# A change to a kernel

A Trainium2 kernel in Tile for eight cores. Each change is traced through the code before it is run; then its result is given, and at the end why.

## The inputs

From the reference program:

~~~python
kernel_name = 'mk_vit_tower_d1_tok_img768_r4_a41bc5'
~~~

The reference program's inputs, by name, type and shape, before any split over the cores:

~~~text
x: bfloat16 [16, 3, 96, 96]
L0_tok_conv_w: bfloat16 [192, 3, 16, 16]
L0_tok_conv_b: bfloat16 [192]
L0_tok_pos_table: bfloat16 [1024, 192]
L0_attn_w_in: bfloat16 [576, 192]
L0_attn_w_out: bfloat16 [192, 192]
L0_ffn_Wg: bfloat16 [128, 192]
L0_ffn_e_bias: bfloat16 [128]
L0_ffn_W_gate_up: bfloat16 [128, 192, 928]
L0_ffn_W_down: bfloat16 [128, 464, 192]
L0_ffn_Wsg: bfloat16 [192, 928]
L0_ffn_Wsu: bfloat16 [192, 928]
L0_ffn_Wsd: bfloat16 [928, 192]
~~~

## The kernel

This version passes the check below. Parts that the changes do not touch are left out, as marked.

~~~python
import contextlib
import numpy as np
import ml_dtypes
import concourse.bass as bass
from concourse import mybir
F32 = mybir.dt.float32
BF = mybir.dt.bfloat16
I32 = mybir.dt.int32
ALU = mybir.AluOpType
ACT = mybir.ActivationFunctionType
AX = mybir.AxisListType
ALL8 = ("core_a", "core_b", "hbm")
MAGIC = 12582912.0
NT = 6
CH = 96
T = 72
# ... lines 17 to 19 left out
def _consts():
    bf = ml_dtypes.bfloat16
    ca = np.eye(128, dtype=np.float32)
    cb = np.zeros((128, 560), np.float32)
    cb[:, 0:128] = np.triu(np.ones((128, 128)), 0)
    cb[:, 128:256] = 1.0
    for r in range(8):
        cb[r, 256 + 16 * r:256 + 16 * r + 16] = 1.0
    cb[:, 384:480] = np.arange(1, 97)[None, :]
    cb[:, 480] = np.arange(128)
    for h in range(6):
        cb[16 * h:16 * h + 16, 481 + h] = 1.0
    for img in range(2):
        for a in range(6):
            for b in range(6):
                row = ((a // 3) * 2 + b // 3) * 9 + (a % 3) * 3 + b % 3
                cb[row, 488 + img * 36 + a * 6 + b] = 1.0
    cb[36, 488:560] = 1.0
    jt = np.zeros((8, 128, NT), np.float32)
    for p in range(8):
        jt[p] = (p + 1 + 8 * np.arange(NT))[None, :]
    return ca.astype(bf), cb.astype(bf), jt
def kernel(tc, ins, outs):
# ... lines 43 to 45 left out
    cb_d = nc.inline_tensor(cb_np, name="cst_b")
    jt_d = nc.inline_tensor(jt_np, name="cst_j")
    V, S, P, G, Q = nc.vector, nc.scalar, nc.tensor, nc.gpsimd, nc.sync
    with contextlib.ExitStack() as es:
        sb = es.enter_context(tc.sbuf_pool(name="sb", bufs=1))
        ev1 = sb.tile([1, 8, 4], F32, name="ev1")
        ev2 = sb.tile([1, 8], F32, name="ev2")
        ev3 = sb.tile([1, 8], F32, name="ev3")
        ev4 = sb.tile([1, 8], F32, name="ev4")
        ev5 = sb.tile([1, 8], F32, name="ev5")
        ev6 = sb.tile([96, 8, 12], F32, name="ev6")
        ev7 = sb.tile([96, 8, 4], F32, name="ev7")
        x2all = sb.tile([128, 5, 192], BF, name="x2all")
# ... lines 59 to 65 stand in the diff
        xs = sb.tile([48, 12, 96], BF, name="xs")
        def load_x(eng, b, c):
            eng.dma_start(out=xs[16 * c:16 * c + 16, 6 * b:6 * b + 6, :], in_=x[b, c].rearrange("(f k) w -> k f w", k=16))
        pos = sb.tile([37, 192], BF, name="pos")
        def load_pos(eng, k, k2):
# ... lines 71 to 77 stand in the diff
        V.memset(wz[:], 0.0)
        cw = sb.tile([96, 2, 768], BF, name="cw")
        ca = sb.tile([128, 128], BF, name="ca")
        cb = sb.tile([128, 560], BF, name="cb")
        win = sb.tile([96, 6, 192], BF, name="win")
# ... lines 83 to 103 stand in the diff
        Q.dma_start(out=ebias[:], in_=ins["L0_ffn_e_bias"].rearrange("(o c) -> o c", o=1).broadcast_to([T, 128]))
        jcol = sb.tile([128, NT], F32, name="jcol")
        pid = Q.partition_id()
        Q.dma_start(out=jcol[:], in_=jt_d[bass.ds(pid, 1)].rearrange("o p j -> (o p) j"))
        wsg = sb.tile([96, 2, 928], BF, name="wsg")
        Q.dma_start(out=wsg[:], in_=ins["L0_ffn_Wsg"].rearrange("(k p) f -> p k f", k=2))
        wsu = sb.tile([96, 2, 928], BF, name="wsu")
        Q.dma_start(out=wsu[:], in_=ins["L0_ffn_Wsu"].rearrange("(k p) f -> p k f", k=2))
        wsd = sb.tile([116, 4, 384], BF, name="wsd")
        Q.dma_start(out=wsd[:], in_=ins["L0_ffn_Wsd"].rearrange("(a p b) f -> p a (b f)", a=4, b=2))
        cc = es.enter_context(tc.collective(
            replica_groups=[list(range(8))],
            shared_outs=[ev1[:], ev2[:], ev3[:], ev4[:], ev5[:], ev6[:], ev7[:], x2all[:], wpall[:], wwall[:], rcv[:], fin[:]], sems=12))
        sems = list(cc.sems)
        def xchg(k, out, in_, **kw):
            inc = cc.remote_dma_broadcast_einops(out, in_, remote_sem=sems[k], **kw)
            return lambda: cc.wait_inc(sems[k], inc, acquire=[out])
        idb = ca[:]
        tri = cb[:, 0:128]
        oneb = cb[:, 128:256]
        rind = cb[0:8, 256:384]
        slot = cb[:, 384:480]
        iotae = cb[:, 480:481]
        pos2 = cb[0:37, 488:560]
        onef = sb.tile([1, 128], F32, name="onef")
        V.memset(onef[:], 1.0 / 127.0)
        o127 = sb.tile([1, 128], F32, name="o127")
        V.memset(o127[:], 127.0)
        on2 = sb.tile([2, 128], F32, name="on2")
        V.memset(on2[:], 1.0)
        mag = sb.tile([128, 1], F32, name="mag")
        V.memset(mag[:], MAGIC)
        n1024 = sb.tile([128, 1], F32, name="n1024")
        V.memset(n1024[:], -1024.0)
# ... lines 138 to 145 stand in the diff
        V.memset(apad[:], 0.0)
        VM = sb.tile([128, 4, 384], BF, name="VM")
        V.memset(VM[:], 0.0)
        st1 = sb.tile([128, 4], F32, name="st1")
        V.memset(st1[:], 1e-8)
        st3 = sb.tile([128, 1], F32, name="st3")
        V.memset(st3[:], 3.0e38)
        x2b = sb.tile([TP, 192], BF, name="x2b")
        V.memset(x2b[:], 0.0)
        wp_ = sb.tile([128, 82], BF, name="wp_")
        V.memset(wp_[:], -1024.0)
        ww_ = sb.tile([128, 80], BF, name="ww_")
        V.memset(ww_[:], 0.0)
        oneT = sb.tile([128, T], F32, name="oneT")
        V.memset(oneT[:], 1.0)
# ... lines 161 to 163 left out
        G.tensor_copy(out=idft[:], in_=ca[:])
        idf = idft[:]
        hmt = sb.tile([96, 6], F32, name="hmt")
        G.tensor_copy(out=hmt[:], in_=cb[0:96, 481:487])
        hmm = sb.tile([96, 6], F32, name="hmm")
        G.tensor_scalar(out=hmm[:], in0=cb[0:96, 481:487], scalar1=-MAGIC, scalar2=None, op0=ALU.mult)
        nmag = sb.tile([128, 1], F32, name="nmag")
        G.memset(nmag[:], -MAGIC)
        with tc.psum_pool(name="psA", bufs=1) as ps:
            def ptile(shape, dt=F32, tag="tp", bufs=3):
                return ps.tile(shape, dt, tag=tag, bufs=bufs, name=tag)
            wps = ptile([128, 512], F32, "ht", 1)
            def heat(n, cols=256):
                for _ in range(n):
                    P.matmul(wps[:, 0:cols], lhsT=wz[:, 0:128], rhs=wz[:, 0:cols], start=True, stop=True)
            heat(6, 512)
            def colred(st, n, op, name):
                tp = ptile([n, 128], F32, "st", 2)
                P.transpose(tp[:], st, idf)
# ... lines 183 to 185 left out
            def bcred(row, mul, f, op, name):
                o = ptile([128, 8 * f], F32, "st", 2)
                P.matmul(o[:], lhsT=mul[:], rhs=row, start=True, stop=True)
                g = sb.tile([128, f], F32, name=name)
                V.tensor_reduce(out=g[:], in_=o[:].rearrange("p (r f) -> p f r", r=8), op=op, axis=AX.X)
                return g
            def recip(a, n, name):
                r = sb.tile([128, n], F32, name=name)
                V.reciprocal(out=r[:], in_=a)
                return r
# ... lines 196 to 202 stand in the diff
                for kk in range(4):
                    for t in range(2):
                        P.transpose(tp[:, kk, t * 96:t * 96 + 96], cwp[:, g4 * 4 + kk, t, :], idb[0:96, 0:96])
                (S.copy if g4 % 2 else V.tensor_copy)(out=cT[:, g4 * 4:g4 * 4 + 4, :], in_=tp[:])
            xsf = xs[:].rearrange("p r w -> p (r w)")
            hps = ptile([T, 192], F32, "mm", 2)
            for k in range(16):
                P.matmul(hps[:], lhsT=xsf[:, k::16], rhs=cT[:, k, :], start=(k == 0), stop=False)
            P.matmul(hps[:], lhsT=pos2, rhs=pos[:], start=False, stop=True)
            wmx = sb.tile([96, 2], F32, name="wmx")
            V.tensor_reduce(out=wmx[:, 0:1], in_=win[:].rearrange("p a b -> p (a b)"), op=ALU.max, axis=AX.X, apply_absolute_value=True)
            V.tensor_reduce(out=wmx[:, 1:2], in_=wout[:].rearrange("p a b -> p (a b)"), op=ALU.max, axis=AX.X, apply_absolute_value=True)
# ... lines 215 to 223 stand in the diff
                mv = sb.tile([T, 2], F32, name=nm + "mv")
                V.bn_aggr(out=mv[:], in_=st[:])
# ... lines 226 to 231 stand in the diff
            for c in range(2):
                tp = ptile([96, 6, 96], BF)
# ... lines 234 to 239 stand in the diff
            wm2 = sb.tile([2, 1], F32, name="wm2")
            V.tensor_reduce(out=wm2[:], in_=tpw2[:], op=ALU.max, axis=AX.X)
            V.bn_aggr(out=mv_ln[:], in_=st_ln[:])
# ... lines 243 to 249 stand in the diff
            V.tensor_scalar(out=sw[:], in0=wb[:], scalar1=1e-8, scalar2=1.0 / 127.0, op0=ALU.max, op1=ALU.mult)
            isw = recip(sw[:], 2, "isw")
            wq = sb.tile([96, 2, 576], F32, name="wq")
            wT = sb.tile([96, 2, 576], F32, name="wT")
            for c in range(2):
                S.activation(out=wq[:, c].rearrange("k (p t) -> k t p", t=6), in_=wtp[c][:], func=ACT.Identity, scale=isw[0:96, 0:1], bias=mag[0:96, :])
# ... lines 256 to 264 stand in the diff
            V.tensor_scalar(out=wT[:, 0], in0=wq[:, 0], scalar1=MAGIC, scalar2=None, op0=ALU.subtract)
            xT = sb.tile([96, 2, T], F32, name="xT")
            V.tensor_copy(out=xT[:], in_=tpx[:])
            V.tensor_scalar(out=wT[:, 1], in0=wq[:, 1], scalar1=MAGIC, scalar2=None, op0=ALU.subtract)
            r4 = recip(w4[:], 1, "r4")
            V.tensor_scalar(out=r4[:], in0=r4[:], scalar1=1e-8, scalar2=None, op0=ALU.mult)
            woq = sb.tile([96, 2, 192], F32, name="woq")
            woT = sb.tile([96, 2, 192], BF, name="woT")
            tpo = ptile([96, 2, 2, 96], BF)
            for c in range(2):
# ... lines 275 to 280 stand in the diff
                for c in range(2):
                    P.matmul(qk[:, t, :], lhsT=wT[:, c, t * 96:t * 96 + 96], rhs=xT[:, c, :], start=(c == 0), stop=(c == 1))
            V.tensor_reduce(out=st1[0:96, 3:4], in_=xT[:].rearrange("p a b -> p (a b)"), op=ALU.max, axis=AX.X, apply_absolute_value=True)
            V.tensor_reduce(out=st1[0:96, 0:3], in_=qk[:].rearrange("p (g t) n -> p g (t n)", g=3), op=ALU.max, axis=AX.X, apply_absolute_value=True)
            m1 = colred(st1[:], 4, ALU.max, "m1")
            e1 = ev1[:].rearrange("o r p -> o (r p)")
            w = xchg(0, e1, m1[:], repeat="R p f -> S f (R p)")
            V.tensor_scalar(out=woT[:], in0=woq[:], scalar1=MAGIC, scalar2=None, op0=ALU.subtract)
            heat(6)
# ... lines 290 to 310 stand in the diff
            sp = ptile([108, 8, 36], F32, "mm", 2)
            for t3 in range(2):
                for c in range(2):
                    for i in range(2):
                        P.matmul(sp[:, (c * 2 + i) * 2 + t3, :], lhsT=qm[:, c, i, 3 * t3:3 * t3 + 3, :].rearrange("p h n -> p (h n)"),
                                 rhs=ki[:, c, 36 * i:36 * i + 36], start=True, stop=True)
            V.tensor_reduce(out=st2[0:108, :], in_=sp[:].rearrange("p a b -> p (a b)"), op=ALU.max, axis=AX.X, apply_absolute_value=True)
            heat(2)
            m2 = colred(st2[:], 1, ALU.max, "m2")
            w = xchg(1, ev2[:], m2[:], repeat="R p f -> S p (R f)")
# ... lines 321 to 328 left out
            vt = ptile([128, 4, 96], F32, "mm", 2)
            for c in range(2):
                for i in range(2):
                    P.matmul(vt[:, c * 2 + i, :], lhsT=vpad[:, c, i, :], rhs=idb[0:96, 0:96], start=True, stop=True)
            S.copy(out=VM[0:36, :, 0:336].rearrange("p b (i s) -> p b i s", s=112)[:, :, :, 0:16],
                   in_=vt[0:36, :, 0:48].rearrange("p b (i d) -> p b i d", d=16))
            S.copy(out=VM[64:100, :, 48:384].rearrange("p b (i s) -> p b i s", s=112)[:, :, :, 0:16],
                   in_=vt[64:100, :, 48:96].rearrange("p b (i d) -> p b i d", d=16))
            xq = sb.tile([96, 2, T], F32, name="xq")
            G.tensor_scalar(out=xq[:], in0=xT[:], scalar1=f1[0:96, 3:4], scalar2=MAGIC, op0=ALU.mult, op1=ALU.add)
            G.tensor_scalar(out=xq[:], in0=xq[:], scalar1=MAGIC, scalar2=g1[0:96, 3:4], op0=ALU.subtract, op1=ALU.mult)
            heat(5)
# ... lines 341 to 349 left out
            for hf in H:
                S.activation(out=S1[:, hf], in_=sp[:, hf], func=ACT.Identity, scale=f2[0:108, :], bias=mag[0:108, :])
            V.tensor_scalar(out=rmx[:], in0=rowm[:], scalar1=f2[0:108, :], scalar2=MAGIC, op0=ALU.mult, op1=ALU.add)
            V.tensor_scalar(out=ss[:], in0=g2[:], scalar1=sqk[:], scalar2=None, op0=ALU.mult)
            heat(8)
            for hf in H:
                V.tensor_tensor(out=S1[:, hf], in0=S1[:, hf], in1=rmx[:, hf].unsqueeze(2).to_broadcast([108, 4, 36]), op=ALU.subtract)
                S.activation(out=Ex[:, hf], in_=S1[:, hf], func=ACT.Exp, scale=ss[0:108, :])
            for hf in H:
                V.tensor_reduce(out=sm[:, hf], in_=Ex[:, hf], op=ALU.add, axis=AX.X)
            V.tensor_reduce(out=st3[0:108, :], in_=sm[:], op=ALU.min, axis=AX.X)
            heat(2)
            m3 = colred(st3[:], 1, ALU.min, "m3")
            w = xchg(2, ev3[:], m3[:], repeat="R p f -> S p (R f)")
            rs = sb.tile([108, 8], F32, name="rs")
            V.reciprocal(out=rs[:], in_=sm[:])
            V.tensor_tensor(out=Ex[:], in0=Ex[:], in1=rs[:].unsqueeze(2).to_broadcast([108, 8, 36]), op=ALU.mult)
# ... lines 367 to 369 left out
            S.copy(out=wgT[:], in_=tpg[:])
            heat(6)
# ... lines 372 to 376 left out
            heat(2)
            for q2 in range(2):
                V.tensor_scalar(out=apad[:, 2 * q2:2 * q2 + 2, :, 0:36], in0=Ex[:, 4 * q2:4 * q2 + 4].rearrange("p (b t) k -> p b t k", t=2),
                                scalar1=f3[0:108, :], scalar2=128.0, op0=ALU.mult, op1=ALU.add)
# ... lines 381 to 383 left out
            V.tensor_scalar(out=aT[:], in0=tp[:], scalar1=-128.0, scalar2=None, op0=ALU.add)
            heat(2)
            cp = ptile([96, 2, T], F32, "mm", 2)
# ... lines 387 to 392 left out
            heat(2)
            m4 = colred(st4[:], 1, ALU.max, "m4")
            w = xchg(3, ev4[:], m4[:], repeat="R p f -> S p (R f)")
# ... lines 396 to 399 left out
            V.tensor_scalar(out=rav[:], in0=rav[:], scalar1=1e-8, scalar2=None, op0=ALU.mult)
            heat(6)
            w()
            g4 = bcred(ev4[:], onef, 1, ALU.max, "g4")
            f4 = recip(g4[:], 1, "f4")
            ct = sb.tile([96, 2, T], F32, name="ct")
            V.tensor_scalar(out=ct[:], in0=cp[:], scalar1=f4[0:96, :], scalar2=MAGIC, op0=ALU.mult, op1=ALU.add)
            ci = sb.tile([96, 2, T], BF, name="ci")
# ... lines 408 to 414 stand in the diff
                for c in range(2):
                    P.matmul(yp[:, t, :], lhsT=woT[:, c, t * 96:t * 96 + 96], rhs=ci[:, c, :], start=(c == 0), stop=(c == 1))
            V.tensor_reduce(out=st5[0:96, :], in_=yp[:].rearrange("p a b -> p (a b)"), op=ALU.max, axis=AX.X, apply_absolute_value=True)
            heat(2)
            m5 = colred(st5[:], 1, ALU.max, "m5")
            w = xchg(4, ev5[:], m5[:], repeat="R p f -> S p (R f)")
            sco = sb.tile([128, 1], F32, name="sco")
            V.tensor_scalar(out=sco[:], in0=g4[:], scalar1=sav[:], scalar2=None, op0=ALU.mult)
            heat(6)
# ... lines 424 to 428 left out
            V.tensor_scalar(out=r[:], in0=yp[:], scalar1=f5[0:96, :], scalar2=MAGIC, op0=ALU.mult, op1=ALU.add)
            V.tensor_scalar(out=sy[:], in0=g5[:], scalar1=sco[:], scalar2=None, op0=ALU.mult)
            V.tensor_scalar(out=r[:], in0=r[:], scalar1=MAGIC, scalar2=sy[0:96, :], op0=ALU.subtract, op1=ALU.mult)
            V.tensor_tensor(out=r[:], in0=r[:], in1=xq[:], op=ALU.add)
# ... lines 433 to 435 left out
            w = xchg(5, ev6[:], st6[:], repeat="R p f -> S p R f")
            st7 = sb.tile([96, 4], F32, name="st7")
            V.tensor_reduce(out=st7[:, 0:2], in_=r[:], op=ALU.max, axis=AX.X)
            V.tensor_reduce(out=st7[:, 2:4], in_=r[:], op=ALU.min, axis=AX.X)
            w7 = xchg(11, ev7[:], st7[:], repeat="R p f -> S p R f")
            w()
            mv = sb.tile([96, 2, 2], F32, name="mv")
# ... lines 443 to 449 stand in the diff
            gn = sb.tile([96, 2], F32, name="gn")
            V.tensor_reduce(out=gn[:], in_=ev7[:, :, 2:4].rearrange("p r f -> p f r"), op=ALU.min, axis=AX.X)
# ... lines 452 to 457 stand in the diff
            tp7 = ptile([1, 2, 96], F32, "st", 2)
            for c in range(2):
                P.transpose(tp7[:, c, :], gs[:, c:c + 1], idf[0:96, 0:96])
            rn = sb.tile([96, 2, T], F32, name="rn")
            V.tensor_scalar(out=rn[:, 0], in0=r[:, 0], scalar1=mv[:, 0, 0:1], scalar2=rs6[:, 0:1], op0=ALU.subtract, op1=ALU.mult)
            m7 = sb.tile([1, 1], F32, name="m7")
            V.tensor_reduce(out=m7[:], in_=tp7[:].rearrange("o c p -> o (c p)"), op=ALU.max, axis=AX.X)
            b7 = ptile([128, 1], F32, "st", 2)
            P.matmul(b7[:], lhsT=onef[:], rhs=m7[:], start=True, stop=True)
            V.tensor_scalar(out=rn[:, 1], in0=r[:, 1], scalar1=mv[:, 1, 0:1], scalar2=rs6[:, 1:2], op0=ALU.subtract, op1=ALU.mult)
            heat(4)
# ... lines 469 to 471 left out
            V.tensor_scalar(out=rn[:], in0=rn[:], scalar1=f7[0:96, :], scalar2=MAGIC, op0=ALU.mult, op1=ALU.add)
            rq = sb.tile([96, 2, T], BF, name="rq")
            V.tensor_scalar(out=rq[:], in0=rn[:], scalar1=MAGIC, scalar2=None, op0=ALU.subtract)
            hp = ptile([T, 192], F32, "mm", 2)
            for c in range(2):
                P.matmul(hp[:, 96 * c:96 * c + 96], lhsT=rq[:, c, :], rhs=idb[0:96, 0:96], start=True, stop=True)
            h1 = sb.tile([T, 192], F32, name="h1")
            V.scalar_tensor_tensor(out=h1[:], in0=hp[:], scalar=s7[0:T, :], in1=h0[:], op0=ALU.mult, op1=ALU.add)
# ... lines 480 to 485 stand in the diff
            for k in range(2):
                P.transpose(tp[:, k, :], x2[:, 96 * k:96 * k + 96], idf[0:T, 0:T])
            x2T = sb.tile([96, 2, T], F32, name="x2T")
            V.tensor_copy(out=x2T[:], in_=tp[:])
            x2Tb = sb.tile([96, 2, T], BF, name="x2Tb")
            S.copy(out=x2Tb[:], in_=tp[:])
# ... lines 492 to 497 stand in the diff
            V.tensor_tensor(out=chs[:, 0:128], in0=sig[:], in1=ebias[:], op=ALU.add)
            mx8 = sb.tile([T, 8], F32, name="mx8")
            V.max(out=mx8[:], in_=chs[:])
            rep = sb.tile([T, 130], F32, name="rep")
# ... lines 502 to 516 stand in the diff
            V.tensor_scalar(out=wsum[:], in0=wsum[:], scalar1=1e-20, scalar2=None, op0=ALU.add)
# ... lines 518 to 546 stand in the diff
            tot = sb.tile([128, 1], F32, name="tot")
# ... lines 548 to 565 stand in the diff
                b = sb.tile([116, 2, 384], BF, name=f"wdn{j}")
                e = Q.value_load(ei[0:1, j:j + 1], min_val=0, max_val=127)
                Q.dma_start(out=a[:], in_=wgu_d[bass.ds(e, 1)].rearrange("o (k p) f -> p (o k) f", k=2))
# ... lines 569 to 608 stand in the diff
                for k in range(2):
# ... lines 610 to 616 stand in the diff
                V.tensor_copy(out=wsl[:], in_=xg[:, 192:193])
                st_[j].update(xgs=xgs, wsl=wsl)
            def transp(j):
                O = st_[j]["O"]
                otp = ptile([CH, 5, 128], BF, "ot")
                for t in range(5):
                    P.transpose(otp[:, t, :], O[:, t, :], idb)
                OT = sb.tile([CH, 5, 128], BF, name=f"OT{j}")
                S.copy(out=OT[:], in_=otp[:])
                st_[j]["OT"] = OT
            def gateup(j):
                xgs = st_[j]["xgs"]
                gp = ptile([116, 4, CH], F32, "g")
                up = ptile([116, 4, CH], F32, "u")
                for gi, dst in ((0, gp), (1, up)):
                    for m in range(4):
                        st = gi * 464 + (m // 2) * 232 + m % 2
                        for k in range(2):
                            P.matmul(dst[:, m, :], lhsT=wgu[j][:, k, st:st + 231:2], rhs=xgs[:, k, :], start=(k == 0), stop=(k == 1))
                sg = sb.tile([116, 4, CH], BF, name=f"sg{j}")
                S.activation(out=sg[:], in_=gp[:], func=ACT.Silu)
                it = sb.tile([116, 4, CH], BF, name=f"it{j}")
                V.tensor_tensor(out=it[:], in0=up[:], in1=sg[:], op=ALU.mult)
                st_[j]["it"] = it
            def down(j):
                it = st_[j]["it"]
                yp = ptile([CH, 200], F32, "y", 2)
                for m in range(4):
                    P.matmul(yp[:, 0:192], lhsT=it[:, m, :], rhs=wdn[j][:, m // 2, 192 * (m % 2):192 * (m % 2) + 192], start=(m == 0), stop=(m == 3))
                ys = sb.tile([CH, 192], BF, name=f"ys{j}")
                S.activation(out=ys[:], in_=yp[:, 0:192], func=ACT.Copy, scale=st_[j]["wsl"][:])
                st_[j]["ys"] = ys
# ... lines 649 to 684 stand in the diff
~~~

## The check

Each version is built for the chip and then run in the instruction-level simulator with its race detector on. The run must end, and the outputs must be finite and agree with the reference within bounds. A version can fail by a data race, a semaphore race, a deadlock, NaN or inf, wrong values, a read of memory that it has not written, or a refusal by the build. The simulator fills memory that was never written with NaN and refuses most reads of bytes that still belong to an earlier tile. Tile gives a tile its slot at its first write; tiles of one tag take their slots in the order in which the code first writes them, while other ready work may be reordered; a deadlock over slots is found when the kernel is built.

## Change 1, to the kernel above

~~~diff
--- before.py
+++ after.py
@@ -59,7 +59,7 @@
         wpall = sb.tile([128, 8, 82], BF, name="wpall")
         wwall = sb.tile([128, 8, 80], BF, name="wwall")
         rcv = sb.tile([TP, 8, 192], BF, name="rcv")
-        fin = sb.tile([T, 8, 192], BF, name="fin")
+        fin = sb.tile([36, 8, 2, 192], BF, name="fin")
         x = ins["x"]
         ptab = ins["L0_tok_pos_table"]
         wgu_d, wd_d = ins["L0_ffn_W_gate_up"], ins["L0_ffn_W_down"]
@@ -71,7 +71,8 @@
             st = k * 512 + k2 * 16
             src = ptab[st:st + 480, :].rearrange("(l r) c -> l r c", r=160)[:, 0:11:5, :]
             eng.dma_start(out=pos[(2 * k + k2) * 9:(2 * k + k2) * 9 + 9, :], in_=src)
-        man = es.enter_context(tc.manual_schedule(engines={mybir.EngineType.PE, mybir.EngineType.Activation, mybir.EngineType.DVE, mybir.EngineType.Pool}))
+        man = tc.manual_schedule(engines={mybir.EngineType.PE, mybir.EngineType.Activation, mybir.EngineType.DVE, mybir.EngineType.Pool})
+        man.__enter__()
         dum = sb.tile([1, 4], F32, name="dum")
         V.memset(dum[:], 0.0)
         wz = sb.tile([128, 512], BF, name="wz")
@@ -83,21 +84,21 @@
         wout = sb.tile([96, 2, 192], BF, name="wout")
         Q.dma_start(out=cw[:], in_=ins["L0_tok_conv_w"].rearrange("(t p) c k q -> p t (c k q)", p=96))
         S.dma_start(out=ca[:], in_=ca_d[:, :])
-        S.activation(out=dum[0:1, 2:3], in_=dum[0:1, 3:4], func=ACT.Exp)
         load_x(G, 0, 0)
+        S.dma_start(out=cb[:], in_=cb_d[:, :])
+        load_x(Q, 0, 1)
+        load_x(G, 0, 2)
+        load_x(G, 1, 0)
+        load_x(Q, 1, 1)
+        load_x(G, 1, 2)
         Q.dma_start(out=win[:], in_=ins["L0_attn_w_in"].rearrange("(p t) c -> p t c", t=6))
-        load_x(S, 0, 1)
-        load_x(G, 0, 2)
-        load_x(S, 1, 0)
-        load_x(G, 1, 1)
-        load_x(S, 1, 2)
+        load_pos(G, 1, 0)
+        load_pos(G, 1, 1)
+        load_pos(Q, 0, 0)
         Q.dma_start(out=wout[:], in_=ins["L0_attn_w_out"].rearrange("(p t) c -> p t c", t=2))
-        S.dma_start(out=cb[:], in_=cb_d[:, :])
-        load_pos(Q, 0, 0)
         load_pos(Q, 0, 1)
-        load_pos(G, 1, 0)
-        load_pos(S, 1, 1)
         Q.dma_start(out=pos[36:37, :], in_=ins["L0_tok_conv_b"].rearrange("(o c) -> o c", o=1))
+        S.activation(out=dum[0:1, 2:3], in_=dum[0:1, 3:4], func=ACT.Sqrt)
         wg = sb.tile([128, 192], BF, name="wg")
         Q.dma_start(out=wg[:], in_=ins["L0_ffn_Wg"][:, :])
         ebias = sb.tile([T, 128], BF, name="ebias")
@@ -138,8 +139,8 @@
         thr2 = sb.tile([128, 2], F32, name="thr2")
         V.memset(thr2[:, 0:1], 0.5)
         V.memset(thr2[:, 1:2], 96.5)
-        mhalf = sb.tile([128, 2], F32, name="mhalf")
-        V.memset(mhalf[:], -0.5)
+        eps5 = sb.tile([128, 1], F32, name="eps5")
+        V.memset(eps5[:], 1e-5)
         vpad = sb.tile([96, 2, 2, 128], BF, name="vpad")
         V.memset(vpad[:], 0.0)
         apad = sb.tile([108, 4, 2, 64], BF, name="apad")
@@ -196,7 +197,7 @@
             cwp = sb.tile([96, 16, 2, 48], BF, name="cwp")
             cwv = cw[:].rearrange("p t (r k) -> p k t r", k=16)
             V.tensor_copy(out=cwp[:, 0:8], in_=cwv[:, 0:8])
-            S.copy(out=cwp[:, 8:16], in_=cwv[:, 8:16])
+            V.tensor_copy(out=cwp[:, 8:16], in_=cwv[:, 8:16])
             cT = sb.tile([48, 16, 192], BF, name="cT")
             for g4 in range(4):
                 tp = ptile([48, 4, 192], BF)
@@ -215,9 +216,9 @@
             h0 = sb.tile([T, 192], F32, name="h0")
             V.tensor_copy(out=h0[:], in_=hps[:])
             def rsqrt(out, var, p, n, nm):
-                ve = sb.tile([p, n], F32, name=nm)
-                G.tensor_scalar(out=ve[:], in0=var, scalar1=1e-5, scalar2=None, op0=ALU.add)
-                G.tensor_tensor(out=out, in0=ve[:], in1=mhalf[0:p, 0:n], op=ALU.pow)
+                sd = sb.tile([p, n], F32, name=nm)
+                S.activation(out=sd[:], in_=var, func=ACT.Sqrt, bias=eps5[0:p, :])
+                V.reciprocal(out=out, in_=sd[:])
             def layernorm(h, hsrc, out, nm):
                 st = sb.tile([T, 6], F32, name=nm + "st")
                 V.bn_stats(out=st[:], in_=hsrc)
@@ -226,6 +227,7 @@
                 rs = sb.tile([T, 1], F32, name=nm + "rs")
                 rsqrt(rs[:], mv[:, 1:2], T, 1, nm + "ve")
                 V.tensor_scalar(out=out, in0=h, scalar1=mv[:, 0:1], scalar2=rs[:], op0=ALU.subtract, op1=ALU.mult)
+            heat(4)
             st_ln = sb.tile([T, 6], F32, name="st_ln")
             mv_ln = sb.tile([T, 2], F32, name="mv_ln")
             wtp = []
@@ -234,6 +236,7 @@
                 for t in range(6):
                     P.transpose(tp[:, t, :], win[:, t, c * 96:c * 96 + 96], idb[0:96, 0:96])
                 wtp.append(tp)
+            heat(2)
             tpw2 = ptile([2, 96], F32, "st", 2)
             P.transpose(tpw2[:], wmx[:], idf[0:96, 0:96])
             V.bn_stats(out=st_ln[:], in_=h0[:])
@@ -243,7 +246,12 @@
             wdiag = sb.tile([2, 2], F32, name="wdiag")
             V.tensor_scalar(out=wdiag[:], in0=idf[0:2, 0:2], scalar1=wm2[:], scalar2=None, op0=ALU.mult)
             rs_ln = sb.tile([T, 1], F32, name="rs_ln")
-            rsqrt(rs_ln[:], mv_ln[:, 1:2], T, 1, "ln1ve")
+            sd_ln = sb.tile([T, 1], F32, name="sd_ln")
+            S.activation(out=sd_ln[:], in_=mv_ln[:, 1:2], func=ACT.Sqrt, bias=eps5[0:T, :])
+            V.reciprocal(out=rs_ln[:], in_=sd_ln[:])
+            xl = sb.tile([T, 192], F32, name="xl")
+            V.tensor_scalar(out=xl[:], in0=h0[:], scalar1=mv_ln[:, 0:1], scalar2=rs_ln[:], op0=ALU.subtract, op1=ALU.mult)
+            heat(4)
             wb = ptile([128, 2], F32, "st", 2)
             P.matmul(wb[:], lhsT=on2[:], rhs=wdiag[:], start=True, stop=True)
             sw = sb.tile([128, 2], F32, name="sw")
@@ -256,9 +264,6 @@
             V.tensor_scalar(out=st1[96:128, 0:3], in0=isw[96:128, 0:1].to_broadcast([32, 3]), scalar1=1e-8, scalar2=None, op0=ALU.mult)
             w4 = sb.tile([128, 1], F32, name="w4")
             V.tensor_scalar(out=w4[:], in0=sw[:, 0:1], scalar1=sw[:, 0:1], scalar2=0.25, op0=ALU.mult, op1=ALU.mult)
-            xl = sb.tile([T, 192], F32, name="xl")
-            V.tensor_scalar(out=xl[:], in0=h0[:], scalar1=mv_ln[:, 0:1], scalar2=rs_ln[:], op0=ALU.subtract, op1=ALU.mult)
-            heat(2)
             tpx = ptile([96, 2, T], F32)
             for c in range(2):
                 P.transpose(tpx[:, c, :], xl[:, c * 96:c * 96 + 96], idf[0:T, 0:T])
@@ -275,6 +280,7 @@
                 for t in range(2):
                     P.transpose(tpo[:, c, t, :], wout[:, t, c * 96:c * 96 + 96], idb[0:96, 0:96])
             S.activation(out=woq[:].rearrange("k c (p t) -> k c t p", t=2), in_=tpo[:], func=ACT.Identity, scale=isw[0:96, 1:2], bias=mag[0:96, :])
+            S.activation(out=dum[0:1, 2:3], in_=woq[0:1, 0, 0:1], func=ACT.Exp)
             wgT = sb.tile([96, 2, 128], F32, name="wgT")
             qk = ptile([96, 6, T], F32, "mm", 2)
             for t in range(6):
@@ -290,21 +296,21 @@
             w()
             g1 = bcred(e1, onef, 4, ALU.max, "g1")
             f1 = recip(g1[:], 4, "f1")
-            tq = sb.tile([96, 3, 2, T], F32, name="tq")
+            tqs = [sb.tile([96, 2, T], F32, name=f"tq{i}") for i in range(3)]
             qv = qk[:].rearrange("p (g t) n -> p g t n", g=3)
             qm = sb.tile([96, 2, 2, 6, 36], BF, name="qm")
-            tq0 = tq[:, 0].rearrange("p c (i n) -> p c i n", i=2)
+            tq0 = tqs[0][:].rearrange("p c (i n) -> p c i n", i=2)
             ki = sb.tile([96, 2, T], BF, name="ki")
-            V.tensor_scalar(out=tq[:, 0], in0=qv[:, 0], scalar1=f1[0:96, 0:1], scalar2=MAGIC, op0=ALU.mult, op1=ALU.add)
-            S.activation(out=tq[:, 1], in_=qv[:, 1], func=ACT.Identity, scale=f1[0:96, 1:2], bias=mag[0:96, :])
+            V.tensor_scalar(out=tqs[0][:], in0=qv[:, 0], scalar1=f1[0:96, 0:1], scalar2=MAGIC, op0=ALU.mult, op1=ALU.add)
+            S.activation(out=tqs[1][:], in_=qv[:, 1], func=ACT.Identity, scale=f1[0:96, 1:2], bias=mag[0:96, :])
             for h in range(4):
                 V.tensor_scalar(out=qm[:, :, :, h, :], in0=tq0, scalar1=MAGIC, scalar2=hmt[:, h:h + 1], op0=ALU.subtract, op1=ALU.mult)
             for h in (4, 5):
                 S.activation(out=qm[:, :, :, h, :], in_=tq0, func=ACT.Identity, scale=hmt[:, h:h + 1], bias=hmm[:, h:h + 1])
-            V.tensor_scalar(out=ki[:], in0=tq[:, 1], scalar1=MAGIC, scalar2=None, op0=ALU.subtract)
-            S.activation(out=tq[:, 2], in_=qv[:, 2], func=ACT.Identity, scale=f1[0:96, 2:3], bias=mag[0:96, :])
+            V.tensor_scalar(out=ki[:], in0=tqs[1][:], scalar1=MAGIC, scalar2=None, op0=ALU.subtract)
+            S.activation(out=tqs[2][:], in_=qv[:, 2], func=ACT.Identity, scale=f1[0:96, 2:3], bias=mag[0:96, :])
             for d in range(2):
-                S.activation(out=vpad[:, :, :, 64 * d:64 * d + 36], in_=tq[:, 2].rearrange("p c (i n) -> p c i n", i=2), func=ACT.Identity, bias=nmag[0:96, :])
+                S.activation(out=vpad[:, :, :, 64 * d:64 * d + 36], in_=tqs[2][:].rearrange("p c (i n) -> p c i n", i=2), func=ACT.Identity, bias=nmag[0:96, :])
             st2 = sb.tile([128, 1], F32, name="st2")
             V.tensor_scalar(out=st2[:], in0=f1[:, 0:1], scalar1=f1[:, 1:2], scalar2=r4[:], op0=ALU.mult, op1=ALU.mult)
             heat(6)
@@ -408,7 +414,7 @@
             V.tensor_scalar(out=ci[:], in0=ct[:], scalar1=MAGIC, scalar2=None, op0=ALU.subtract)
             st5 = sb.tile([128, 1], F32, name="st5")
             V.tensor_scalar(out=st5[:], in0=f4[:], scalar1=rav[:], scalar2=None, op0=ALU.mult)
-            S.activation(out=dum[0:1, 0:1], in_=f4[0:1, :], func=ACT.Sigmoid)
+            S.activation(out=dum[0:1, 0:1], in_=f4[0:1, :], func=ACT.Sqrt)
             heat(4)
             yp = ptile([96, 2, T], F32, "mm", 2)
             for t in range(2):
@@ -443,7 +449,8 @@
             for c in range(2):
                 V.bn_aggr(out=mv[:, c, :], in_=ev6[:, :, 6 * c:6 * c + 6])
             rs6 = sb.tile([96, 2], F32, name="rs6")
-            rsqrt(rs6[:], mv[:, :, 1], 96, 2, "ve6")
+            sd6 = sb.tile([96, 2], F32, name="sd6")
+            S.activation(out=sd6[:], in_=mv[:, :, 1], func=ACT.Sqrt, bias=eps5[0:96, :])
             w7()
             gx = sb.tile([96, 2], F32, name="gx")
             V.tensor_reduce(out=gx[:], in_=ev7[:, :, 0:2].rearrange("p r f -> p f r"), op=ALU.max, axis=AX.X)
@@ -452,6 +459,7 @@
             V.tensor_tensor(out=gx[:], in0=gx[:], in1=mv[:, :, 0], op=ALU.subtract)
             V.tensor_tensor(out=gn[:], in0=mv[:, :, 0], in1=gn[:], op=ALU.subtract)
             V.tensor_tensor(out=gx[:], in0=gx[:], in1=gn[:], op=ALU.max)
+            V.reciprocal(out=rs6[:], in_=sd6[:])
             gs = sb.tile([96, 2], F32, name="gs")
             V.tensor_tensor(out=gs[:], in0=gx[:], in1=rs6[:], op=ALU.mult)
             heat(8)
@@ -480,6 +488,7 @@
             heat(8)
             x2 = sb.tile([T, 192], F32, name="x2")
             layernorm(h1[:], h1[:], x2[:], "ln2")
+            S.activation(out=dum[0:1, 0:1], in_=h1[0:1, 0:1], func=ACT.Sigmoid)
             S.copy(out=x2b[0:T, :], in_=x2[:])
             wx2 = xchg(6, x2all[:], x2b[:], repeat="R (t q) c -> S (R q) t c", sizes={"q": 16})
             tp = ptile([96, 2, T], F32)
@@ -492,6 +501,21 @@
             lp = ptile([T, 128], F32, "mm", 2)
             for k in range(2):
                 P.matmul(lp[:], lhsT=x2T[:, k, :], rhs=wgT[:, k, :], start=(k == 0), stop=(k == 1))
+            sint = sb.tile([116, 8, T], BF, name="sint")
+            sgp, sup = [None, None], [None, None]
+            def sh_gu(hf):
+                gp = ptile([116, 4, CH], F32)
+                up = ptile([116, 4, CH], F32)
+                for w_, dst in ((wsg, gp), (wsu, up)):
+                    for m in range(4):
+                        st = (2 * hf + m // 2) * 232 + m % 2
+                        for k in range(2):
+                            P.matmul(dst[:, m, 0:T], lhsT=w_[:, k, st:st + 231:2], rhs=x2Tb[:, k, :], start=(k == 0), stop=(k == 1))
+                sgp[hf], sup[hf] = gp, up
+            def sh_act(hf):
+                sg = sb.tile([116, 4, T], BF, name=f"ssg{hf}")
+                S.activation(out=sg[:], in_=sgp[hf][:, :, 0:T], func=ACT.Silu)
+                return sg
             sig = sb.tile([T, 128], F32, name="sig")
             S.activation(out=sig[:], in_=lp[:], func=ACT.Sigmoid)
             S.activation(out=dum[0:1, 1:2], in_=sig[0:1, 0:1], func=ACT.Silu)
@@ -502,15 +526,17 @@
             V.match_replace(out=rep[:], in_to_replace=mx8[:], in_values=chs[:], imm_value=-3.0e38)
             msk = sb.tile([T, 128], BF, name="msk")
             V.tensor_tensor(out=msk[:], in0=rep[:, 0:128], in1=chs[:, 0:128], op=ALU.not_equal)
-            tpm = ptile([128, T], BF)
+            sh_gu(0)
+            tpm = ptile([128, T], BF, "st", 2)
             P.transpose(tpm[:], msk[:], idb[0:T, 0:T])
             big = sb.tile([128, T], F32, name="big")
             S.activation(out=big[:], in_=tpm[:], func=ACT.Identity, scale=1100.0, bias=n1024[:])
             cs = sb.tile([128, T], F32, name="cs")
             V.tensor_tensor_scan(out=cs[:], data0=oneT[:], data1=tpm[:], initial=0.0, op0=ALU.mult, op1=ALU.add)
+            V.tensor_tensor(out=wp_[:, 0:T], in0=cs[:], in1=big[:], op=ALU.min)
             G.tensor_copy(out=wp_[:, 80:81], in_=cs[:, T - 1:T])
-            V.tensor_tensor(out=wp_[:, 0:T], in0=cs[:], in1=big[:], op=ALU.min)
             wpo = xchg(7, wpall[:], wp_[:], repeat="R p f -> S p R f")
+            sg0 = sh_act(0)
             wsel = sb.tile([T, 128], F32, name="wsel")
             wsum = sb.tile([T, 1], F32, name="wsum")
             V.scalar_tensor_tensor(out=wsel[:], in0=sig[:], scalar=1.0, in1=msk[:], op0=ALU.mult, op1=ALU.mult, accum_out=wsum[:])
@@ -518,29 +544,17 @@
             V.reciprocal(out=wsum[:], in_=wsum[:])
             wselb = sb.tile([T, 128], BF, name="wselb")
             V.tensor_scalar(out=wselb[:], in0=wsel[:], scalar1=wsum[:], scalar2=2.5, op0=ALU.mult, op1=ALU.mult)
-            tpw = ptile([128, T], BF)
+            sh_gu(1)
+            tpw = ptile([128, T], BF, "st", 2)
             P.transpose(tpw[:], wselb[:], idb[0:T, 0:T])
+            sg1 = sh_act(1)
             S.copy(out=ww_[:, 0:T], in_=tpw[:])
             www = xchg(8, wwall[:], ww_[:], repeat="R p f -> S p R f")
-        with tc.psum_pool(name="psB", bufs=1) as ps:
-            def ptile(shape, dt, tag, bufs=1):
-                return ps.tile(shape, dt, tag=tag, bufs=bufs, name=tag)
-            acc = [ptile([128, 512], F32, f"acc{i}") for i in range(2)]
-            sint = sb.tile([116, 8, T], BF, name="sint")
-            for hf in range(2):
-                gp = ptile([116, 4, CH], F32, "g")
-                up = ptile([116, 4, CH], F32, "u")
-                for w_, dst in ((wsg, gp), (wsu, up)):
-                    for m in range(4):
-                        st = (2 * hf + m // 2) * 232 + m % 2
-                        for k in range(2):
-                            P.matmul(dst[:, m, 0:T], lhsT=w_[:, k, st:st + 231:2], rhs=x2Tb[:, k, :], start=(k == 0), stop=(k == 1))
-                sg = sb.tile([116, 4, CH], BF, name=f"ssg{hf}")
-                S.activation(out=sg[:, :, 0:T], in_=gp[:, :, 0:T], func=ACT.Silu)
-                V.tensor_tensor(out=sint[:, hf * 4:hf * 4 + 4, :], in0=up[:, :, 0:T], in1=sg[:, :, 0:T], op=ALU.mult)
-            yp = ptile([T, 200], F32, "y", 2)
+            V.tensor_tensor(out=sint[:, 0:4, :], in0=sup[0][:, :, 0:T], in1=sg0[:], op=ALU.mult)
+            V.tensor_tensor(out=sint[:, 4:8, :], in0=sup[1][:, :, 0:T], in1=sg1[:], op=ALU.mult)
+            ysh = ptile([T, 192], F32, "mm", 2)
             for m in range(8):
-                P.matmul(yp[:, 0:192], lhsT=sint[:, m, :], rhs=wsd[:, m // 2, 192 * (m % 2):192 * (m % 2) + 192], start=(m == 0), stop=(m == 7))
+                P.matmul(ysh[:], lhsT=sint[:, m, :], rhs=wsd[:, m // 2, 192 * (m % 2):192 * (m % 2) + 192], start=(m == 0), stop=(m == 7))
             hsh = sb.tile([T, 192], F32, name="hsh")
             wpo()
             cnt = wpall[:, :, 80]
@@ -548,18 +562,27 @@
             V.tensor_reduce(out=tot[:], in_=cnt, op=ALU.add, axis=AX.X)
             ab = sb.tile([128, 2], BF, name="ab")
             V.tensor_tensor(out=ab[:], in0=tot[:].to_broadcast([128, 2]), in1=thr2[:], op=ALU.is_gt)
-            ip = ptile([128, 2], F32, "y", 2)
+            ip = ptile([128, 2], F32, "st", 2)
             P.matmul(ip[:], lhsT=tri, rhs=ab[:], start=True, stop=False, skip_group_check=True)
             P.matmul(ip[:, 1:2], lhsT=oneb, rhs=ab[:, 0:1], start=False, stop=True, skip_group_check=True)
+            ntp = ptile([1, 2], F32, "st", 2)
+            P.matmul(ntp[:], lhsT=oneb[:, 0:1], rhs=ab[:], start=True, stop=True)
             idx = sb.tile([128, 2], F32, name="idx")
             V.tensor_tensor(out=idx[:], in0=ip[:], in1=ab[:], op=ALU.mult)
             sel = sb.tile([128, 2, NT], BF, name="sel")
             V.tensor_tensor(out=sel[:], in0=jcol[:].unsqueeze(1).to_broadcast([128, 2, NT]), in1=idx[:].unsqueeze(2).to_broadcast([128, 2, NT]), op=ALU.is_equal)
-            ep = ptile([1, NT], F32, "y", 2)
+            ep = ptile([1, NT], F32, "st", 2)
             P.matmul(ep[:], lhsT=iotae, rhs=sel[:, 0, :], start=True, stop=False)
             P.matmul(ep[:], lhsT=iotae, rhs=sel[:, 1, :], start=False, stop=True)
+            s2 = sb.tile([128, 2, NT], BF, name="s2")
+            V.tensor_tensor(out=s2[:, 0, :], in0=sel[:, 0, :], in1=sel[:, 1, :], op=ALU.add)
             ei = sb.tile([1, NT], I32, name="ei")
             V.tensor_copy(out=ei[:], in_=ep[:])
+            V.tensor_scalar(out=s2[:, 1, :], in0=sel[:, 1, :], scalar1=-96.0, scalar2=None, op0=ALU.mult)
+            inc = sb.tile([128, 8], F32, name="inc")
+            V.tensor_tensor_scan(out=inc[:], data0=oneT[:, 0:8], data1=cnt, initial=0.0, op0=ALU.mult, op1=ALU.add)
+            off = sb.tile([128, 8], BF, name="off")
+            V.tensor_tensor(out=off[:], in0=inc[:], in1=cnt, op=ALU.subtract)
             wgu, wdn = [], []
             for j in range(NT):
                 a = sb.tile([96, 2, 928], BF, name=f"wgu{j}")
@@ -569,40 +592,44 @@
                 Q.dma_start(out=b[:], in_=wd_d[bass.ds(e, 1)].rearrange("o (a p b) f -> p (o a) (b f)", a=2, b=2))
                 wgu.append(a)
                 wdn.append(b)
-            s2 = sb.tile([128, 2, NT], BF, name="s2")
-            V.tensor_tensor(out=s2[:, 0, :], in0=sel[:, 0, :], in1=sel[:, 1, :], op=ALU.add)
-            V.tensor_scalar(out=s2[:, 1, :], in0=sel[:, 1, :], scalar1=-96.0, scalar2=None, op0=ALU.mult)
-            inc = sb.tile([128, 8], F32, name="inc")
-            V.tensor_tensor_scan(out=inc[:], data0=oneT[:, 0:8], data1=cnt, initial=0.0, op0=ALU.mult, op1=ALU.add)
-            off = sb.tile([128, 8], BF, name="off")
-            V.tensor_tensor(out=off[:], in0=inc[:], in1=cnt, op=ALU.subtract)
-            wmr = sb.tile([128, 2, 5, 8, 16], BF, name="wmr")
-            S.copy(out=wmr[:, 0], in_=wpall[:, :, 0:80].rearrange("p r (t q) -> p t r q", q=16))
+            wmr0 = sb.tile([128, 5, 8, 16], BF, name="wmr0")
+            S.copy(out=wmr0[:], in_=wpall[:, :, 0:80].rearrange("p r (t q) -> p t r q", q=16))
             www()
-            G.tensor_copy(out=wmr[:, 1], in_=wwall[:].rearrange("p r (t q) -> p t r q", q=16))
-            op_ = ptile([8, NT], F32, "y", 2)
+            wmr1 = sb.tile([128, 5, 8, 16], BF, name="wmr1")
+            G.tensor_copy(out=wmr1[:], in_=wwall[:].rearrange("p r (t q) -> p t r q", q=16))
+            op_ = ptile([8, NT], F32, "st", 2)
             P.matmul(op_[:], lhsT=off[:], rhs=s2[:, 0, :], start=True, stop=False)
             P.matmul(op_[:], lhsT=oneb[:, 0:8], rhs=s2[:, 1, :], start=False, stop=True)
             offs = sb.tile([8, NT], BF, name="offs")
             V.tensor_copy(out=offs[:], in_=op_[:])
-            pcp = ptile([128, 5, NT], F32, "y", 2)
-            pc = sb.tile([128, 2, 5, NT], BF, name="pc")
+            pcp = ptile([128, 5, NT], F32, "st", 2)
+            pc = sb.tile([128, 5, NT], BF, name="pc")
+            pw = sb.tile([128, 5, NT], BF, name="pw")
             for t in range(5):
-                P.matmul(pcp[:, t, :], lhsT=wmr[:, 0, t].rearrange("p r q -> p (r q)"), rhs=s2[:, 0, :], start=True, stop=False)
+                P.matmul(pcp[:, t, :], lhsT=wmr0[:, t].rearrange("p r q -> p (r q)"), rhs=s2[:, 0, :], start=True, stop=False)
                 P.matmul(pcp[:, t, :], lhsT=rind, rhs=offs[:], start=False, stop=True)
-            V.tensor_copy(out=pc[:, 0], in_=pcp[:])
-            pcw = ptile([128, 5, NT], F32, "y", 2)
-            for t in range(5):
-                P.matmul(pcw[:, t, :], lhsT=wmr[:, 1, t].rearrange("p r q -> p (r q)"), rhs=s2[:, 0, :], start=True, stop=True)
-            V.tensor_copy(out=pc[:, 1], in_=pcw[:])
-            V.tensor_tensor(out=hsh[:], in0=yp[:, 0:192], in1=h1[:], op=ALU.add)
-            wx2()
+            V.tensor_copy(out=pc[:], in_=pcp[:])
+            nti = sb.tile([1, 2], F32, name="nti")
+            V.tensor_copy(out=nti[:], in_=ntp[:])
+            nt_i = sb.tile([1, 1], I32, name="nt_i")
             st_ = {}
             def mk_O(j):
                 O = sb.tile([128, 5, CH], BF, name=f"O{j}")
                 V.tensor_tensor(out=O[:], in0=slot.unsqueeze(1).to_broadcast([128, 5, CH]),
-                                in1=pc[:, 0, :, j:j + 1].to_broadcast([128, 5, CH]), op=ALU.is_equal)
+                                in1=pc[:, :, j:j + 1].to_broadcast([128, 5, CH]), op=ALU.is_equal)
                 st_[j] = {"O": O}
+            mk_O(0)
+            pcw = ptile([128, 5, NT], F32, "st", 2)
+            for t in range(5):
+                P.matmul(pcw[:, t, :], lhsT=wmr1[:, t].rearrange("p r q -> p (r q)"), rhs=s2[:, 0, :], start=True, stop=True)
+            V.tensor_copy(out=pw[:], in_=pcw[:])
+            V.tensor_tensor(out=hsh[:], in0=ysh[:], in1=h1[:], op=ALU.add)
+            V.tensor_tensor(out=nt_i[:], in0=nti[:, 0:1], in1=nti[:, 1:2], op=ALU.add)
+            wx2()
+        with tc.psum_pool(name="psB", bufs=1) as ps:
+            def ptile(shape, dt, tag, bufs=1):
+                return ps.tile(shape, dt, tag=tag, bufs=bufs, name=tag)
+            acc = [ptile([128, 512], F32, f"acc{i}") for i in range(2)]
             def gather(j):
                 O = st_[j]["O"]
                 xg = ptile([96, 200], F32, "xg")
@@ -610,7 +637,7 @@
                     for t in range(5):
                         P.matmul(xg[:, 96 * k:96 * k + 96], lhsT=x2all[:, t, 96 * k:96 * k + 96], rhs=O[:, t, :], start=(t == 0), stop=(t == 4))
                 for t in range(5):
-                    P.matmul(xg[:, 192:193], lhsT=O[:, t, :], rhs=pc[:, 1, t, j:j + 1], start=(t == 0), stop=(t == 4))
+                    P.matmul(xg[:, 192:193], lhsT=O[:, t, :], rhs=pw[:, t, j:j + 1], start=(t == 0), stop=(t == 4))
                 xgs = sb.tile([96, 2, CH], BF, name=f"xgs{j}")
                 V.tensor_copy(out=xgs[:].rearrange("p a b -> p (a b)"), in_=xg[:, 0:192])
                 wsl = sb.tile([CH, 1], F32, name=f"wsl{j}")
@@ -649,36 +676,49 @@
             def combine(j):
                 OT, ys = st_[j]["OT"], st_[j]["ys"]
                 for t, b, o, c0, c1 in ((0, 0, 0, 0, 192), (1, 0, 192, 0, 192), (4, 0, 384, 0, 128), (2, 1, 0, 0, 192), (3, 1, 192, 0, 192), (4, 1, 384, 128, 192)):
-                    P.matmul(acc[b][:, o:o + c1 - c0], lhsT=OT[:, t, :], rhs=ys[:, c0:c1], start=(j == 0 and o == 0), stop=(j == NT - 1),
+                    P.matmul(acc[b][:, o:o + c1 - c0], lhsT=OT[:, t, :], rhs=ys[:, c0:c1], start=(j == 0 and o == 0), stop=True,
                              skip_group_check=True)
-            mk_O(0)
+            NS = NT - 1
             gather(0)
             transp(0)
             mk_O(1)
-            for j in range(NT):
+            for j in range(NS):
                 gateup(j)
                 if j:
                     combine(j - 1)
-                if j + 1 < NT:
+                if j + 1 < NS:
                     gather(j + 1)
                 down(j)
-                if j + 1 < NT:
+                if j + 1 < NS:
                     transp(j + 1)
                 if j + 2 < NT:
                     mk_O(j + 2)
-            combine(NT - 1)
+            combine(NS - 1)
+            man.__exit__(None, None, None)
+            nreg = nc.values_load(nt_i[0:1, 0:1], min_val=0, max_val=256)
+            with tc.If(nreg > 8 * NS):
+                j = NS
+                gather(j)
+                transp(j)
+                gateup(j)
+                down(j)
+                combine(j)
             part = sb.tile([128, 5, 192], BF, name="part")
             V.tensor_copy(out=part[:, 0:2, :].rearrange("p a b -> p (a b)"), in_=acc[0][:, 0:384])
             S.copy(out=part[:, 2:4, :].rearrange("p a b -> p (a b)"), in_=acc[1][:, 0:384])
             V.tensor_copy(out=part[:, 4, 0:128], in_=acc[0][:, 384:512])
-            V.tensor_copy(out=part[:, 4, 128:192], in_=acc[1][:, 384:448])
+            S.copy(out=part[:, 4, 128:192], in_=acc[1][:, 384:448])
             w = xchg(9, rcv[:], part[:], rearrange="R (S q) t c -> S (t q) R c", sizes={"q": 16})
+            hps = ptile([128, 512], F32, "ot")
+            for _ in range(10):
+                P.matmul(hps[:, 0:256], lhsT=wz[:, 0:128], rhs=wz[:, 0:256], start=True, stop=True)
             w()
             fp = ptile([TP, 192], F32, "xg")
             for r_ in range(8):
                 P.matmul(fp[:], lhsT=idb[0:TP, 0:TP], rhs=rcv[:, r_, :], start=(r_ == 0), stop=(r_ == 7))
             ob = sb.tile([T, 192], BF, name="ob")
             V.tensor_tensor(out=ob[:], in0=fp[0:T, :], in1=hsh[:], op=ALU.add)
-            w = xchg(10, fin[:], ob[:], repeat="R p f -> S p R f")
+            w = xchg(10, fin[:], ob[:], repeat="R (p e) f -> S p R e f", sizes={"e": 2})
             w()
-        Q.dma_start(out=outs[0].rearrange("(r b) t f -> (b t) r f", b=2), in_=fin[:])
+        Q.dma_start(out=outs[0].rearrange("b t f -> (b t) f").rearrange("(r p e) f -> p r (e f)", r=8, e=2),
+                    in_=fin[:].rearrange("p r e f -> p r (e f)"))
~~~

### Trace

1. The hunks in order:
- `fin` becomes `[36, 8, 2, 192]` (6144 bytes a partition, formerly 3072).
- `manual_schedule` is entered by hand, not through `es`.
- The loads of `cb`, `xs` and `pos` move between queues; the dummy activation becomes Sqrt.
- `mhalf` becomes `eps5 [128,1]`; both `cwp` copies go to VectorE.
- `rsqrt` becomes a ScalarE Sqrt plus a VectorE reciprocal; `xl` moves up; `heat` calls are added (tag "ht").
- A dummy Exp reads `woq`; `tq` splits into `tqs`; further dummies use Sqrt and Sigmoid.
- `sd6` and `rs6` replace the `rsqrt` call.
- The shared expert moves into psA: `gp`, `up` on tag "tp" (3), `ysh` on "mm" (2), `tpm`, `tpw` on "st" (2).
- Routing moves into psA on "st", with `ntp`, `nti`, `nt_i` added; `wmr` and `pc` are split.
- The loop runs `NS = 5` trips and trip 5 sits under `tc.If`; `stop=True`; tail heat on "ot"; new `fin` layout and output pattern.

2. Loads. Do all pieces of `xs` and `pos` still arrive? The calls are (0,0), (0,1), (0,2), (1,0), (1,1), (1,2), six of six. For `pos` they are (1,0), (1,1), (0,0), (0,1) plus row 36, so rows 0 to 36 are covered. The same copies ran on ScalarE and sync queues before, so they involve no cast that GpSimd alone could do. Complete.

3. Normalization. `sd_ln`, `sd6` and the `sd` inside `rsqrt` are written by ScalarE before the reciprocals read them. `eps5` is fully memset to 1e-5. The value is 1/sqrt(var+eps), as the pow with -0.5 gave. `rs6` is written by `V.reciprocal(out=rs6[:], in_=sd6[:])` before `gs` and `rn` read it. `xl` now stands after `rs_ln`. The dummies read initialized cells: `dum[0:1, 3:4]`, `woq`, `f4`, `h1`. No gap here.

4. Banks in psA: ht 1, st 2, tp 3, mm 2, eight in all. `[116, 4, 96]` F32 is 1536 bytes, one bank. Does the "tp" chain close? The x2 transpose holds slot 0, `gp0` 1, `up0` 2. `gp1` takes slot 0 once `x2T` and `x2Tb` are copied. `up1` needs `gp0` released, which `sg0 = sh_act(0)` does on ScalarE. ScalarE reaches it after `big`, which needs `tpm`, transposed on TensorE before `sh_gu(1)`. So TensorE waits on ScalarE work that does not depend on `up1`. `sh_act(1)` then needs only `gp1`; `up0` is held until the VectorE product and nothing else needs its slot. The chain ends.

5. Groups within `gp`: m=0 to 3, columns `0:T`, each with start at k=0 and stop at k=1. A later start clears the bank's bits but not the data, as the Trainium skill's PSUM page states, and the earlier group is already finished. The readers take `0:T` only, so columns 72 to 95 stay unread.

6. Tag "st". Order: `tpm`, `tpw`, `ip`, `ntp`, `ep`, `op_`, `pcp`, `pcw`, two slots. `ntp` is read only by `V.tensor_copy(out=nti[:], in_=ntp[:])`, after the `pc` copy. Does `op_` wait on `ntp`? With `ip` in A and `ntp` in B, `ep` takes A after `idx`. A strict rotation would give `op_` slot B, whose release stands later in VectorE's fixed order than `offs` and `pc`: a cycle. The old code answers which applies: its `yp` held one "y" slot from the shared product until `hsh`, while `ip`, `ep`, `op_`, `pcp`, `pcw` all passed through two slots. That would have been impossible under rotation, so a freed slot is reused. Hence `op_` takes A after `ei`, `pcp` takes A after `offs`, and `pcw` either slot after `pc`. It closes.

7. "mm": `lp` and `ysh` are separate slots; `ysh` is consumed by `hsh` before psA ends. All of `sint` 0:8 is written by the two products before the eight matmuls.

8. Tile count. `ntp` contracts a column of ones with `ab`: count of experts above 0.5 and count above 96.5. `nt_i` is their sum, the total number of tiles. `jcol` for j=5 is p+1+40, so 41 to 48; slot 5 is in use on some core only if the total exceeds 40. The test `nreg > 8 * NS` is `nreg > 40`, exact. Counts come from the all-gathered `wpall`, so every core agrees.

9. Loop. First trip j=0: `gateup(0)`, `gather(1)`, `down(0)`, `transp(1)`, `mk_O(2)`. Middle j=3: `combine(2)`, `gather(4)`, `transp(4)`, `mk_O(5)`. Last j=4: `combine(3)`, `down(4)`, no gather; then `combine(4)`. `O5` is thus written outside the If. Inside it, `xgs5`, `wsl5`, `OT5`, `sg5`, `it5`, `ys5` are written before being read, and nothing outside reads them. `wgu[5]` and `wdn[5]` are loaded regardless.

10. `acc` with `stop=True` throughout: the skill says `last_mm` has no effect on hardware. Start occurs only at j=0, o=0 for each bank; the offsets 192 and 384 find cleared bits and overwrite, later trips add, trip 5 adds too. If it is skipped, `acc` is complete from five trips. The reads split as VectorE on `acc[0]` and ScalarE on `acc[1]`, so each bank has one reader.

11. psB banks: acc 2, xg, ot, g, u 1 each, y 2: eight. The tail `hps` is 2 KiB in "ot", with no reader. It waits for the last `otp`, freed by `S.copy`.

12. Manual scheduling ends before the If. Does leaving it before the later-entered pools break nesting? The bodies of these contexts are not printed. Dependencies in the tail are tracked tiles and `acquire` waits, so reordering alone moves no data wrongly.

13. Output. Source `ob` row is p*2+e; `"R (p e) f -> S p R e f"` puts it at `fin[p, R, e]`. Could e, a partition step on the source, be mis-addressed? The skill's DMA page warns that a non-leading dim stepping partitions goes wrong. The existing `"R (t q) c -> S (R q) t c"` likewise carries a source partition index t into the free dim, so the helper already splits such patterns. The output row (r p e) equals 72r+2p+e, the former order. 36*2 = 72 rows, all filled.

14. Weighing: no write is missing and no wait cycle was found. The riskiest new access is `pcp` and `op_` beside the long-lived `ntp`, closed by the freed-slot reuse in step 6. Next come the early exit of manual scheduling with the If, and the partition split in `xchg(10)`. The forecast is a pass, with some doubt on those two.

Verdict before the run: it passes the check (chance of passing: 77 in 100).

### Result

The version produced NaN or inf.

~~~text
concourse.bass_interp.WorkerFailure: Worker process crashed during simulation: 1 (exit code 1), 2 (exit code 1), 3 (exit code 1), 4 (exit code 1), 5 (exit code 1), 6 (exit code 1), 7 (exit code 1), 8 (exit code 1)
Worker 1 raised bass_rust.NonfiniteError: dt.float32@woq_339_set:[[384, 1], [1, 1]]_acted has 1 nonfinite elements, 100%
(The other workers' errors are in this exception's `raised`, and on stderr.)
~~~

## Trying a fix

The message names `woq`, F32, one element in one partition, and calls its activated value nonfinite. The partition step 384 is 2*192, the free size of `woq`. The added line `S.activation(out=dum[0:1, 2:3], in_=woq[0:1, 0, 0:1], func=ACT.Exp)` is the one-element activation of that tile. The activation before it writes `woq` with `bias=mag[0:96, :]`, so the cell holds 12582912 plus a small integer. It is initialized and finite, but its exponential is far above the fp32 range, so the result is inf. The repair can give Exp a small argument while keeping the read of `woq`, which orders the dummy behind the Identity. Scaling by `1.0 / MAGIC` does both. The other printed dummies read zero, the reciprocal `f4`, `h1` or `sig`, and need no change.

~~~diff
--- before.py
+++ after.py
@@ -281,5 +281,5 @@
                     P.transpose(tpo[:, c, t, :], wout[:, t, c * 96:c * 96 + 96], idb[0:96, 0:96])
             S.activation(out=woq[:].rearrange("k c (p t) -> k c t p", t=2), in_=tpo[:], func=ACT.Identity, scale=isw[0:96, 1:2], bias=mag[0:96, :])
-            S.activation(out=dum[0:1, 2:3], in_=woq[0:1, 0, 0:1], func=ACT.Exp)
+            S.activation(out=dum[0:1, 2:3], in_=woq[0:1, 0, 0:1], func=ACT.Exp, scale=1.0 / MAGIC)
             wgT = sb.tile([96, 2, 128], F32, name="wgT")
             qk = ptile([96, 6, T], F32, "mm", 2)
~~~

The argument of Exp becomes about 1, so its result is about 2.72 and finite. Nothing uses that cell's value, and no tile, slot or wait is added. `Sqrt` of `f4` takes a positive finite number. The run stopped early, so everything later is untried: the sixth trip under `tc.If`, the routing in psA and the new layout of `fin`. The build went through, which speaks against a slot deadlock; a race or wrong values there remain the risk. Chance of passing: 82 in 100.

The patched version passed the check.

The pass confirms that the overflow was the only fault the check reports; the patched version was not run on a chip. The patch cures it: the Exp stays, still ordered behind the write of `woq`, and nothing of the change is given up. "Nothing uses that cell's value" is shown only for the printed lines. The pass does not show that any core entered the `tc.If` arm, and it proves no other hunk singly.

## Why change 1 failed

The deciding rule is the one on the skill's ScalarE page: an ACTIVATE computes `func(scale * in + bias)`, so a dummy that gives no scale applies its function to the raw operand. An fp32 exp overflows near 88.7.

Before the change no printed line took a transcendental of a tile that still carried MAGIC. The first dummy Exp read `dum[0:1, 3:4]`, which is zero, and the printed reader of `woq` takes MAGIC off again.

On a chip only the checker objects: the bad value would land in a scratch cell that no printed line reads (not run).

The trace in hindsight. Step 3 went wrong. It passed the dummies with "The dummies read initialized cells: `dum[0:1, 3:4]`, `woq`, `f4`, `h1`", which tests whether the bytes were written but not what they hold or what the function makes of them. It never worked out the argument of the Exp, though the line directly above it has `bias=mag[0:96, :]`, and the check lists NaN or inf as a failure.

Step 14 therefore ranked the slot reuse of "st", the scheduling exit and the einops split as the risks; the patched version keeps all three and passes.

Step 2 also misstates the earlier queues: it names ScalarE and sync, but GpSimd also issued some of these loads, as `load_x(G, 1, 1)` shows. Step 1 is also wrong that the load of `cb` moves between queues: it is `S.dma_start(out=cb[:], in_=cb_d[:, :])` before and after, and only its place in the order changes. Neither slip affects the result.

To carry over. When a change adds a dummy activation to preload a function, work out scale * in + bias from the operand's actual values at that point and check that the function stays finite there, even if nothing reads the output.
